# Start-up loads, basis and loop-weight splitting, and the start of the final node pass reordered in the two-layer RGCN kernel

A Trainium2 kernel in raw Bass, reviewed for correctness before it was run.

## The reference

~~~python
import numpy as np
import jax
import jax.numpy as jnp
def _softmax(x, axis=-1):
    return jax.nn.softmax(x, axis=axis)
def _gelu(x):
    return jax.nn.gelu(x, approximate=True)
def _silu(x):
    return jax.nn.silu(x)
def _sigmoid(x):
    return jax.nn.sigmoid(x)
def _layernorm(x, axis=-1, eps=1e-05):
    m = jnp.mean(x, axis=axis, keepdims=True)
    v = jnp.var(x, axis=axis, keepdims=True)
    return (x - m) / jnp.sqrt(v + eps)
def _scatter_add(tgt, idx, src, axis=0):
    return tgt.at[idx].add(src)
def _segment_sum(src, seg, n):
    return jax.ops.segment_sum(src, seg, n)
kernel_name = 'mk_gnn_preln_d1_gnn_r64_b369c9'
def setup_inputs(seed: int=0):
    np.random.seed(seed)
    _w = jnp.asarray
    def _rec_inputs():
        import jax
        import jax.numpy as jnp
        _gk = jax.random.key(seed)
        x = -2.321e-05 + 0.0625 * jax.random.normal(jax.random.fold_in(_gk, 1), (50000, 256), jnp.float32)
        src = jax.random.randint(jax.random.fold_in(_gk, 2), (12500,), 0, 50000, jnp.int32)
        dst = jnp.minimum((50000 * jax.random.uniform(jax.random.fold_in(_gk, 3), (12500,)) ** 2.0).astype(jnp.int32), 49999)
        _o = jnp.argsort(dst, stable=True)
        src = src[_o]
        dst = dst[_o]
        edge_type_240 = jax.random.randint(jax.random.fold_in(_gk, 12), (12500,), 0, 240, jnp.int32)
        edge_weight = jax.random.uniform(jax.random.fold_in(_gk, 13), (12500,), jnp.float32, 0.0, 0.999994)
        return (x, src, dst, edge_type_240, edge_weight)
    x, src, dst, edge_type_240, edge_weight = _rec_inputs()
    def _L0_gnn_setup():
        import jax, jax.numpy as jnp
        import numpy as np
        N = 50000
        R = 240
        D = 256
        B = 10
        E = 5000
        RATE = 0.1
        LN_EPS = 1e-05
        def _time_decay(etimes, current_time):
            td = jnp.maximum(current_time - etimes, 0.0)
            td = td / (td.max() + 1e-08)
            return jnp.exp(-RATE * td)[:, None]
        def _rgcn_layer(h, basis, comp, loop_w, bias, src, dst, etypes, enorm):
            hsrc = h[src]
            coef = comp[etypes]
            msg = jnp.zeros_like(hsrc)
            for b in range(basis.shape[0]):
                msg = msg + coef[:, b:b + 1] * (hsrc @ basis[b])
            msg = msg * enorm
            agg = jax.ops.segment_sum(msg, dst, num_segments=h.shape[0])
            return agg + bias + h @ loop_w
        key = jax.random.key(seed)
        ks = jax.random.split(key, 16)
        s = 1.0 / np.sqrt(D)
        return {'entity_emb': jax.random.normal(ks[0], (N, D), jnp.float32) * s, 'basis1': jax.random.normal(ks[1], (B, D, D), jnp.float32) * s, 'comp1': jax.random.normal(ks[2], (R, B), jnp.float32) * 0.3, 'loop_w1': jax.random.normal(ks[3], (D, D), jnp.float32) * s, 'bias1': jnp.zeros((D,), jnp.float32), 'basis2': jax.random.normal(ks[4], (B, D, D), jnp.float32) * s, 'comp2': jax.random.normal(ks[5], (R, B), jnp.float32) * 0.3, 'loop_w2': jax.random.normal(ks[6], (D, D), jnp.float32) * s, 'bias2': jnp.zeros((D,), jnp.float32), 'ln_g': jnp.ones((D,), jnp.float32), 'ln_b': jnp.zeros((D,), jnp.float32), 'etimes': jax.random.uniform(ks[7], (E,), jnp.float32), 'current_time': jnp.float32(1.0), 'src': jax.random.randint(ks[8], (E,), 0, N), 'dst': jax.random.randint(ks[9], (E,), 0, N), 'etypes': jax.random.randint(ks[10], (E,), 0, R)}
    _L0_gnn_all = _L0_gnn_setup()
    _L0_gnn_in = {k: v for k, v in _L0_gnn_all.items() if k in ('basis1', 'comp1', 'loop_w1', 'bias1', 'basis2', 'comp2', 'loop_w2', 'bias2', 'ln_g', 'ln_b', 'current_time')}
    del _L0_gnn_all
    return {'x': x, 'src': src, 'dst': dst, 'edge_type_240': edge_type_240, 'edge_weight': edge_weight, 'L0_gnn_basis1': _L0_gnn_in['basis1'], 'L0_gnn_comp1': _L0_gnn_in['comp1'], 'L0_gnn_loop_w1': _L0_gnn_in['loop_w1'], 'L0_gnn_bias1': _L0_gnn_in['bias1'], 'L0_gnn_basis2': _L0_gnn_in['basis2'], 'L0_gnn_comp2': _L0_gnn_in['comp2'], 'L0_gnn_loop_w2': _L0_gnn_in['loop_w2'], 'L0_gnn_bias2': _L0_gnn_in['bias2'], 'L0_gnn_ln_g': _L0_gnn_in['ln_g'], 'L0_gnn_ln_b': _L0_gnn_in['ln_b'], 'L0_gnn_current_time': _L0_gnn_in['current_time']}
def reference(x, src, dst, edge_type_240, edge_weight, L0_gnn_basis1, L0_gnn_comp1, L0_gnn_loop_w1, L0_gnn_bias1, L0_gnn_basis2, L0_gnn_comp2, L0_gnn_loop_w2, L0_gnn_bias2, L0_gnn_ln_g, L0_gnn_ln_b, L0_gnn_current_time):
    import jax
    import jax.numpy as jnp
    def _L0_gnn_ref(entity_emb, basis1, comp1, loop_w1, bias1, basis2, comp2, loop_w2, bias2, ln_g, ln_b, etimes, current_time, src, dst, etypes):
        import jax, jax.numpy as jnp
        import numpy as np
        N = 50000
        R = 240
        D = 256
        B = 10
        E = 5000
        RATE = 0.1
        LN_EPS = 1e-05
        def _time_decay(etimes, current_time):
            td = jnp.maximum(current_time - etimes, 0.0)
            td = td / (td.max() + 1e-08)
            return jnp.exp(-RATE * td)[:, None]
        def _rgcn_layer(h, basis, comp, loop_w, bias, src, dst, etypes, enorm):
            hsrc = h[src]
            coef = comp[etypes]
            msg = jnp.zeros_like(hsrc)
            for b in range(basis.shape[0]):
                msg = msg + coef[:, b:b + 1] * (hsrc @ basis[b])
            msg = msg * enorm
            agg = jax.ops.segment_sum(msg, dst, num_segments=h.shape[0])
            return agg + bias + h @ loop_w
        enorm = _time_decay(etimes, current_time)
        h_init = entity_emb
        h = h_init
        h = jax.nn.relu(_rgcn_layer(h, basis1, comp1, loop_w1, bias1, src, dst, etypes, enorm))
        h = jax.nn.relu(_rgcn_layer(h, basis2, comp2, loop_w2, bias2, src, dst, etypes, enorm))
        h = h + h_init
        mu = h.mean(-1, keepdims=True)
        var = ((h - mu) ** 2).mean(-1, keepdims=True)
        return (h - mu) * jax.lax.rsqrt(var + LN_EPS) * ln_g + ln_b
    h = jnp.maximum(_layernorm(x, axis=-1), 0.0)
    x = x + _L0_gnn_ref(h, L0_gnn_basis1, L0_gnn_comp1, L0_gnn_loop_w1, L0_gnn_bias1, L0_gnn_basis2, L0_gnn_comp2, L0_gnn_loop_w2, L0_gnn_bias2, L0_gnn_ln_g, L0_gnn_ln_b, edge_weight, L0_gnn_current_time, src, dst, edge_type_240)
    return x
_drawn_inputs = setup_inputs
def setup_inputs(seed=0):
    import zlib
    import numpy as np
    out = dict(_drawn_inputs(seed))
    spreads = {'L0_gnn_bias1': (0.0, 0.1),
     'L0_gnn_bias2': (0.0, 0.1),
     'L0_gnn_ln_g': (1.0, 0.2),
     'L0_gnn_ln_b': (0.0, 0.1)}
    factors = {}
    for name, (base, spread) in spreads.items():
        noise = np.random.default_rng([zlib.crc32(name.encode()), seed]).standard_normal(out[name].shape)
        drawn = base * np.exp(spread * noise) if base else spread * noise
        out[name] = jnp.asarray(drawn.astype(out[name].dtype))
    for name, factor in factors.items():
        out[name] = (out[name] * factor).astype(out[name].dtype)
    return out
~~~

## The kernel before

This version passed the check below.

Parts that the change does not touch are left out, as marked.

~~~python
from contextlib import ExitStack
import concourse.bass as bass
from concourse import mybir
ALU = mybir.AluOpType
ACT = mybir.ActivationFunctionType
AX = mybir.AxisListType
F32 = mybir.dt.float32
F32R = mybir.dt.float32r
I32 = mybir.dt.int32
RMAX = bass.bass_isa.ReduceOp.max
P = 128
LN_EPS = 1e-5
RATE = 0.1
def rgcn_kernel(nc, x, src, dst, edge_type, edge_time, basis1, comp1, loop_w1, bias1,
                basis2, comp2, loop_w2, bias2, ln_g, ln_b, current_time, out):
    N, D = x.shape
    E = src.shape[0]
    R, B = comp1.shape
    KH = D // P
    ET = -(-E // P)
    FULL = E // ET
    REST = E - FULL * ET
    TG = 4
    GR = TG * P
    NG = -(-N // GR)
    NQ = NG * TG // 2
    W2 = 2 * D
    NBK = B * D // W2
    assert NBK == 5
    CH = 2 * (NBK - 1)
    TA = 8
    TE = 4
    XS = 4
    ROW_PARTS = 8
    assert KH == 2 and W2 == 512 and B == 2 * NBK and NG % 2 == 0 and ET % 2 == 0
    assert FULL == P - 1 and E - FULL * ET > 0
    pre1 = nc.dram_tensor("pre1", (N + P, D), F32, kind="Internal").ap()
    agg2 = nc.dram_tensor("agg2", (N + P, D), F32, kind="Internal").ap()
    def base(g):
        return N - GR if isinstance(g, int) and g == NG - 1 else g * GR
    def rows(t, g):
        return t[bass.ds(base(g), GR), :].rearrange("(p j) d -> p (j d)", p=P)
    with ExitStack() as ctx:
        def sb(name, shape, dt=F32):
            return ctx.enter_context(nc.sbuf_tensor(name, shape, dt))
        def sem(name):
            return ctx.enter_context(nc.semaphore(name))
        ident = sb("ident", [P, P])
        tril = sb("tril", [P, P])
        ones_rows = sb("ones_rows", [P, P], F32R)
        bias_rows = sb("bias_rows", [P, W2], F32R)
        bias_raw = sb("bias_raw", [2, D])
        bias_hi = sb("bias_hi", [2, D])
        bias_hr = sb("bias_hr", [2, D], F32R)
# ... lines 55 to 93 left out
        msg = ag[:, 1, 0:2 * D].rearrange("p (s d) -> p s d", s=2)
        magg = ag[:, 1, 2 * D:4 * D].rearrange("p (s d) -> p s d", s=2)
        msg_hi = sb("msg_hi", [P, 2, D], F32R)
        msg_lo = sb("msg_lo", [P, 2, D], F32R)
# ... lines 98 to 106 left out
        def carve(at, n):
            return spot[:, at * W2:(at + n) * W2].rearrange("p (s w) -> p s w", w=W2)
        h0, v, y, yg, xb = carve(0, 2), carve(2, 4), carve(6, 2), carve(8, 4), carve(12, 4)
        cst = sb("cst", [P, 2, 6])
        cmv = sb("cmv", [P, 2, 2, 2])
        cstd = sb("cstd", [P, 2, 2])
        cnr = sb("cnr", [P, 2, 2, 2])
        psT = [ctx.enter_context(nc.psum_tensor(f"psT{i}", [P, W2], F32)) for i in range(2)]
        psM = [ctx.enter_context(nc.psum_tensor(f"psM{i}", [P, W2], F32)) for i in range(NBK)]
        psS = ctx.enter_context(nc.psum_tensor("psS", [P, W2], F32))
        s_w = sem("s_w")
        s_pool_go = sem("s_pool_go")
        s_dve_go = sem("s_dve_go")
        s_small = sem("s_small")
        s_edges = sem("s_edges")
        s_dst_row = sem("s_dst_row")
        s_clear = sem("s_clear")
        s_const = sem("s_const")
        s_pool = sem("s_pool")
        s_loop_hi = sem("s_loop_hi")
        s_loop_lo = sem("s_loop_lo")
        s_bias = sem("s_bias")
        s_bias_hi = sem("s_bias_hi")
        s_basis_raw = sem("s_basis_raw")
        s_basis_hi = [sem(f"s_basis_hi{l}") for l in range(2)]
        s_basis_lo = [sem(f"s_basis_lo{l}") for l in range(2)]
        s_td = sem("s_td")
        s_tmax = sem("s_tmax")
# ... lines 135 to 178 left out
        def after(eng, s, count):
            if not isinstance(count, int) or count > 0:
                eng.wait_ge(s, count)
        def ran(i, n):
            return not isinstance(i, int) or 0 <= i < n
        def looped(eng, first, trips, late, body):
            for it in range(first, 1):
                body(it)
            with eng.Fori(1, trips - late) as it:
                body(it)
            for it in range(trips - late, trips):
                body(it)
        def node_loop(eng, body):
            looped(eng, -1, NQ // TA + 2, 3, body)
        def edge_loop(eng, body):
            looped(eng, -1, ET // TE + 1, 2, body)
        block = ctx.enter_context(nc.Block())
        def flat(v):
            return v.rearrange("(a n) -> a n", a=1)
        @block.sync
        def _(sp):
            sp.dma_start(loop_raw[:, 0], loop_w1.rearrange("(k p) n -> p k n", p=P)).then_inc(s_w, 16)
            sp.dma_start(loop_raw[:, 1], loop_w2.rearrange("(k p) n -> p k n", p=P)).then_inc(s_w, 16)
            for r in range(2):
                sp.dma_start(bias_raw[r:r + 1, :], flat(bias1)).then_inc(s_small, 16)
            sp.dma_start(ctime[:, :], flat(current_time).to_broadcast([P, 1])).then_inc(s_small, 16)
            for j in range(2):
                sp.dma_start(g_bc[:, j, :], flat(ln_g).to_broadcast([P, D])).then_inc(s_small, 16)
                sp.dma_start(b_bc[:, j, :], flat(ln_b).to_broadcast([P, D])).then_inc(s_small, 16)
            def load_x(it):
                for k in range(XS):
                    g = XS * it + k
                    if not ran(g, NG):
                        continue
                    after(sp, a_zd, 2 * g - 2 * XS + 2)
                    after(sp, a_za, 2 * g - 2 * XS + 2)
                    sp.dma_start(xg[:, k], rows(x, g)).then_inc(a_x[k], 16)
            def load_lists():
                for j in range(TG):
                    sp.dma_start(agg_init[:, j, :], flat(bias2).to_broadcast([P, D])).then_inc(s_agg_init, 16)
                sp.wait_ge(s_clear, 5)
                for t, v in ((src_i, src), (type_i, edge_type), (dst_i, dst), (etime, edge_time)):
                    sp.dma_start(t[0:FULL, :], v[0:FULL * ET].rearrange("(p t) -> p t", t=ET)).then_inc(s_edges, 16)
                    sp.dma_start(t[FULL:P, 0:REST], flat(v[FULL * ET:E])).then_inc(s_edges, 16)
            def load_dst_row(part):
                a, b = part * E // ROW_PARTS, (part + 1) * E // ROW_PARTS
                sp.dma_start(dst_row[:, :, :].rearrange("q p t -> q (p t)")[:, a:b],
                             flat(dst)[:, a:b].to_broadcast([P, b - a])).then_inc(s_dst_row, 16)
            def load_basis(basis):
                for kh in range(KH):
                    sp.dma_start(basis_raw[:, kh], basis[:, kh * P:(kh + 1) * P, :].rearrange("b p n -> p b n")
                                 ).then_inc(s_basis_raw, 16)
            load_x(0)
            load_lists()
            with sp.Fori(1, 5) as it:
                load_x(it)
            load_basis(basis1)
            for it in range(5, 5 + ROW_PARTS):
                load_x(it)
                load_dst_row(it - 5)
            with sp.Fori(5 + ROW_PARTS, NG // XS) as it:
                load_x(it)
            load_x(NG // XS)
            sp.wait_ge(s_agg_init, 16 * TG)
            with sp.Fori(0, NG - 1) as g:
                sp.wait_ge(e[0]["hi"], g + 1)
                sp.dma_start(rows(agg2, g), agg_init[:, :, :].rearrange("p j d -> p (j d)")).then_inc(s_agg, 16)
            sp.wait_ge(s_agg, 16 * (NG - 1))
            sp.dma_start(rows(agg2, NG - 1), agg_init[:, :, :].rearrange("p j d -> p (j d)")).then_inc(s_agg, 16)
            sp.wait_ge(s_basis_hi[0], KH)
            sp.wait_ge(s_basis_lo[0], KH)
            load_basis(basis2)
            def load_c(it):
                for k in range(XS):
                    g = XS * it + k
                    if not ran(g, NG):
                        continue
                    s = k % 2
                    after(sp, c_tr, 2 * g - 2)
                    sp.dma_start(zg[:, s], rows(pre1, g)).then_inc(c_p[s], 16)
                    after(sp, c_xb, 2 * g - 2 * XS + 2)
                    after(sp, c_h0, 2 * g - 2 * XS + 2)
                    sp.dma_start(xg[:, k], rows(x, g)).then_inc(c_x[k], 16)
                    if isinstance(g, int) and g == 0:
                        sp.wait_ge(e[1]["scat"], 16 * ET)
                    after(sp, c_mm, 2 * g - 2)
                    sp.dma_start(ag[:, s], rows(agg2, g)).then_inc(c_a[s], 16)
            sp.wait_ge(e[0]["scat"], 16 * ET)
            load_c(0)
            with sp.Fori(1, NG // XS) as it:
                load_c(it)
            load_c(NG // XS)
            sp.wait_ge(c_out[0], 16 * (NG // 2))
            sp.wait_ge(c_out[1], 16 * (NG // 2))
        @block.gpsimd
        def _(pool):
            pool.memset(ident[:], 0.0).then_inc(s_pool, 1)
            pool.memset(tril[:], 1.0).then_inc(s_pool, 1)
            pool.memset(ones_rows[:].bitcast(F32), 0.0).then_inc(s_pool, 1)
            pool.wait_ge(s_pool, 3)
            pool.affine_select(out=ident[:], in_=ident[:], compare_op=ALU.not_equal, fill=1.0, base=0,
                               pattern=[[-1, P]], channel_multiplier=1).then_inc(s_const, 1)
            pool.affine_select(out=tril[:], in_=tril[:], compare_op=ALU.is_gt, fill=0.0, base=0,
# ... lines 282 to 291 left out
            pool.iota(spare[:], pattern=[[0, ET]], base=N, channel_multiplier=1,
                      allow_small_or_imprecise_dtypes=True).then_inc(s_dst, 1)
            pool.wait_ge(s_dst, 1)
            for t in (pre1, agg2):
                pool.dma_start(t[N:N + P, :], zero_row[:]).then_inc(s_dummy, 16)
            pool.wait_ge(s_edges, 16 * 8)
            pool.tensor_copy(src_type[:, :, 0], src_i[:]).then_inc(s_pool, 1)
            pool.tensor_copy(src_type[:, :, 1], type_i[:]).then_inc(s_pool, 1)
            pool.wait_ge(s_pool, 5)
            pool.wait_ge(s_td, 3)
            pool.partition_all_reduce(tmax[:, 1:2], tmax[:, 0:1], P, RMAX).then_inc(s_tmax, 1)
            for l in range(2):
                el = e[l]
                table = x if l == 0 else pre1
                comp = comp1 if l == 0 else comp2
                target = pre1 if l == 0 else agg2
                if l == 0:
                    pool.wait_ge(s_dummy, 32)
                else:
                    pool.wait_ge(e[0]["scat"], 16 * ET)
                    pool.wait_ge(e[0]["cw"], ET)
                    pool.wait_ge(e[0]["tr"], ET)
# ... lines 314 to 328 left out
                def scatter(t, s):
# ... lines 330 to 338 left out
                    pool.indirect_dma_start(out=target[:, :],
                                            out_offset=bass.IndirectOffsetOnAxis(ap=sidx[:, s, :], axis=0),
                                            in_=magg[:, s], in_offset=None, compute_op=ALU.add
                                            ).then_inc(el["scat"], 16)
                def edges(it):
                    for k in range(TE):
# ... lines 345 to 350 left out
            def nodes_c(it):
                for k in range(TA):
                    q = TA * it + k - 3
                    if ran(q, NQ):
                        h = (k - 3) % 2
                        if h == 0:
                            pool.wait_ge(c_x[(k - 3) // 2 % XS], 16 * (it + 1 + (k - 3) // TA))
                        after(pool, c_o, q - 3)
                        pool.tensor_tensor(xb[:, (k - 3) % 4], xg[:, (k - 3) // 2 % XS, h * W2:(h + 1) * W2],
                                           b_bc[:, :, :].rearrange("p j d -> p (j d)"), ALU.add).then_inc(c_xb, 1)
                        pool.wait_ge(c_y, q + 1)
                        pool.tensor_tensor(yg[:, (k - 3) % 4], y[:, h],
                                           g_bc[:, :, :].rearrange("p j d -> p (j d)"), ALU.mult).then_inc(c_yg, 1)
            node_loop(pool, nodes_c)
        @block.tensor
        def _(pe):
            pe.wait_ge(s_const, 5)
            pe.wait_ge(s_bias, 2)
            pe.wait_ge(s_loop_hi, 1)
            pe.wait_ge(s_loop_lo, 1)
            def transposes(bank, tile, done):
                n = tile.shape[1] // P
                for i in range(n):
                    last = pe.transpose(psT[bank][:, i * P:(i + 1) * P], tile[:, i * P:(i + 1) * P], ident[:])
                last.then_inc(done, 1)
            def node_products(layer, b, done):
                for j in range(2):
                    o = psM[b][:, j * D:(j + 1) * D]
                    for kh in range(KH):
                        c = (j * KH + kh) * P
                        for h, w in ((hi, loop_hi), (hi, loop_lo), (lo, loop_hi)):
                            last = pe.matmul(o, h[:, b, c:c + P], w[:, layer, kh, :], start=False,
                                             stop=(j == 1 and kh == KH - 1 and h is lo), skip_group_check=True)
                last.then_inc(done, 1)
            def nodes_a(it):
                for k in range(TA):
                    q = TA * it + k
                    if ran(q + 1, NQ):
                        pe.wait_ge(a_zd, q + 2)
                        pe.wait_ge(a_za, q + 2)
                        after(pe, a_hi, q)
                        after(pe, a_lo, q)
                        h = (k + 1) % 2
                        transposes(h, zg[:, (k + 1) // 2 % 2, h * W2:(h + 1) * W2], a_tr)
                    if ran(q, NQ):
                        after(pe, a_ev, q - 1)
                        pe.wait_ge(a_hi, q + 1)
                        pe.wait_ge(a_lo, q + 1)
                        pe.matmul(psM[k % 2][:], ones_rows[:], bias_rows[:], start=True, stop=False, skip_group_check=True)
                        node_products(0, k % 2, a_mm)
            def nodes_c(it):
                for k in range(TA):
                    q = TA * it + k
                    if ran(q + 1, NQ):
                        h, s = (k + 1) % 2, (k + 1) // 2 % 2
                        if h == 0:
                            pe.wait_ge(c_p[s], 16 * (2 * it + (k + 1) // 4 + 1))
                        after(pe, c_hi, q)
                        after(pe, c_lo, q)
                        transposes(h, zg[:, s, h * W2:(h + 1) * W2], c_tr)
                    if ran(q, NQ):
                        h, s = k % 2, k // 2 % 2
                        if h == 0:
                            pe.wait_ge(c_a[s], 16 * (2 * it + k // 4 + 1))
                        after(pe, c_v, q - 1)
                        pe.matmul(psM[h][:], ident[:], ag[:, s, h * W2:(h + 1) * W2], start=True, stop=False,
                                  skip_group_check=True)
                        pe.wait_ge(c_hi, q + 1)
                        pe.wait_ge(c_lo, q + 1)
                        node_products(1, h, c_mm)
            node_loop(pe, nodes_a)
            for l in range(2):
                el = e[l]
                def transpose_edges(t, s, turn):
                    if l == 0:
                        pe.wait_ge(el["z"], t + 1)
                    else:
                        pe.wait_ge(el["row"][s], 16 * (turn + 1))
                    transposes(s % 2, xe[:, s], el["tr"])
                def combine_duplicates(t, s):
                    pe.wait_ge(el["same"], t + 1)
                    pe.wait_ge(el["mhi"], t + 1)
                    after(pe, el["magg"], t)
                    pe.matmul(psS[:, 0:D], same[:, s], msg_hi[:, s], start=True, stop=False)
                    pe.wait_ge(el["mlo"], t + 1)
                    pe.matmul(psS[:, 0:D], same[:, s], msg_lo[:, s], start=False, stop=True).then_inc(el["smm"], 1)
                if l == 0:
                    pe.wait_ge(a_ev, NQ)
                else:
                    pe.wait_ge(e[0]["magg"], ET)
                def edges(it):
                    for k in range(TE):
                        t = TE * it + k
                        for b in range(NBK):
                            if ran(t, ET):
                                if b == 0:
                                    if isinstance(t, int) and t == 0:
                                        pe.wait_ge(s_basis_hi[l], KH)
                                        pe.wait_ge(s_basis_lo[l], KH)
                                    pe.wait_ge(el["hi"], t + 1)
                                    pe.wait_ge(el["lo"], t + 1)
                                    after(pe, el["init"], 2 * t)
                                else:
                                    after(pe, el["comb"], CH * (t - 1) + 2 * b)
                                n = 0
                                for kh in range(KH):
                                    for h, w in ((hi, basis_hi), (hi, basis_lo), (lo, basis_hi)):
                                        last = pe.matmul(psM[b][:], h[:, k % 2, kh * P:(kh + 1) * P],
                                                         w[:, kh, b * W2:(b + 1) * W2], start=(n == 0), stop=(n == 3 * KH - 1))
                                        n += 1
                                last.then_inc(el["mm"], 1)
                            if b == 1 and ran(t + 1, ET):
                                transpose_edges(t + 1, (k + 1) % TE, it + (k + 1) // TE)
                            if b == 3 and ran(t - 1, ET):
                                combine_duplicates(t - 1, (k - 1) % 2)
                edge_loop(pe, edges)
            pe.wait_ge(e[1]["magg"], ET)
            node_loop(pe, nodes_c)
        @block.scalar
        def _(act):
            act.wait_ge(s_w, 32)
            act.activation(loop_hi[:], loop_raw[:], ACT.Copy).then_inc(s_loop_hi, 1)
            act.wait_ge(s_small, 16 * 7)
            act.activation(bias_hr[:], bias_raw[:], ACT.Copy).then_inc(s_bias_hi, 1)
            act.wait_ge(s_const, 5)
            def split_hi(s, w, done):
                act.activation(hi[:, s, 0:w], psT[s][:, 0:w], ACT.Relu).then_inc(done, 1)
            def nodes_a(it):
                for k in range(TA):
                    q = TA * it + k
                    if ran(q - 1, NQ):
                        h, s = (k - 1) % 2, (k - 1) // 2 % 2
                        if h == 0:
                            after(act, a_out[s], 16 * (2 * it + (k - 1) // 4))
                        act.wait_ge(a_mm, q)
                        act.activation(og[:, s, h * W2:(h + 1) * W2], psM[h][:], ACT.Copy).then_inc(a_ev, 1)
                    if ran(q + 1, NQ):
                        act.wait_ge(a_tr, q + 2)
                        after(act, a_mm, q)
                        split_hi((k + 1) % 2, W2, a_hi)
                    if ran(q + 2, NQ):
                        act.wait_ge(a_nmr, 4 * it + (k + 2) // 2 + 1)
                        after(act, a_tr, q - 1)
                        h, s = k % 2, (k + 2) // 2
                        o = h * W2 + D
                        c = bass.ds(4 * TG * it + TG * s + 2 * h + 1, 1)
                        act.activation(zg[:, s % 2, o:o + D], xg[:, s % XS, o:o + D], ACT.Identity,
                                       bias=nmr[:, c], scale=rstd[:, c]).then_inc(a_za, 1)
                    if k % 2 == 0 and ran(4 * it + k // 2 + 2, NG):
                        g = 4 * it + k // 2 + 2
                        act.wait_ge(a_mv, g + 1)
                        after(act, a_rstd, g - 1)
                        act.activation(std[:, k // 2 % 2], mv[:, k // 2 % 2, :, 1], ACT.Sqrt, bias=eps[:]).then_inc(a_std, 1)
                    if k % 2 == 0 and ran(4 * it + k // 2 - 1, NG):
                        g = 4 * it + k // 2 - 1
                        s = (k // 2 - 1) % 2
                        act.wait_ge(a_ev, 2 * g + 2)
                        if isinstance(g, int) and g == NG - 1:
                            act.wait_ge(a_out[0], 16 * (NG // 2))
                        act.dma_start(rows(pre1, g), og[:, s]).then_inc(a_out[s], 16)
            def decay_edges():
                act.wait_ge(s_td, 6)
                act.activation(decay[:], etime[:], ACT.Exp, scale=-RATE).then_inc(s_exp, 1)
            def split_basis(l):
                for kh in range(KH):
                    act.activation(basis_hi[:, kh], basis_raw[:, kh], ACT.Copy).then_inc(s_basis_hi[l], 1)
            nodes_a(-1)
            nodes_a(0)
            with act.Fori(1, NQ // TA - 1) as it:
                nodes_a(it)
            decay_edges()
            act.wait_ge(s_basis_raw, 16 * KH)
            split_basis(0)
            nodes_a(NQ // TA - 1)
            nodes_a(NQ // TA)
            for l in range(2):
                el = e[l]
                def std_e(t):
                    act.wait_ge(el["mv"], t + 1)
                    act.activation(estd[:], emv[:, 1:2], ACT.Sqrt, bias=eps[:]).then_inc(el["std"], 1)
                def start_e(t, s):
                    act.wait_ge(el["cw"], t + 1)
                    after(act, el["msg"], t - 1)
                    act.wait_ge(el["mm"], NBK * t + 1)
                    for j in range(2):
                        act.activation(acc[:, s, j], psM[0][:, j * D:(j + 1) * D], ACT.Copy, scale=cw[:, s, j:j + 1]
                                       ).then_inc(el["init"], 1)
                def hi_e(t, s):
# ... lines 539 to 541 left out
                def magg_e(t, s):
                    act.wait_ge(el["smm"], t + 1)
                    after(act, el["scat"], 16 * (t - 1))
                    act.activation(magg[:, s], psS[:, 0:D], ACT.Copy).then_inc(el["magg"], 1)
                if l == 1:
                    act.wait_ge(s_basis_raw, 2 * 16 * KH)
                    act.wait_ge(e[0]["mm"], NBK * ET)
                    split_basis(1)
                def edges(it):
                    for k in range(TE):
# ... lines 552 to 554 left out
                        if ran(t - 1, ET):
                            s = (k - 1) % 2
                            act.wait_ge(el["msg"], t)
                            after(act, el["smm"], t - 2)
                            act.activation(msg_hi[:, s], msg[:, s], ACT.Copy).then_inc(el["mhi"], 1)
                        if ran(t + 1, ET):
                            hi_e(t + 1, (k + 1) % 2)
# ... lines 562 to 566 left out
            def nodes_c(it):
                for k in range(TA):
# ... lines 569 to 574 left out
                    if ran(q - 2, NQ):
                        act.wait_ge(c_mv, q - 1)
                        after(act, c_rstd, q - 3)
                        act.activation(cstd[:, k % 2], cmv[:, k % 2, :, 1], ACT.Sqrt, bias=eps[:]).then_inc(c_std, 1)
                    if ran(q + 1, NQ):
                        act.wait_ge(c_tr, q + 2)
                        after(act, c_mm, q)
                        split_hi((k + 1) % 2, W2, c_hi)
                    if ran(q, NQ):
                        if k % 2 == 0:
                            act.wait_ge(c_x[k // 2], 16 * (it + 1))
                        after(act, c_v, q - 1)
                        h0_c(0)
                        h0_c(1).then_inc(c_h0, 1)
                    if ran(q - 3, NQ):
                        s = (k - 3) % 2
                        act.wait_ge(c_nmr, q - 2)
                        after(act, c_yg, q - 4)
                        for j in range(2):
                            last = act.activation(y[:, s, j * D:(j + 1) * D], v[:, (k - 3) % 4, j * D:(j + 1) * D],
                                                  ACT.Identity, bias=cnr[:, s, 1, j:j + 1], scale=cnr[:, s, 0, j:j + 1])
                        last.then_inc(c_y, 1)
                    if k % 2 == 1 and ran(4 * it + k // 2 - 3, NG):
                        g, s = 4 * it + k // 2 - 3, (k // 2 - 3) % 2
                        act.wait_ge(c_o, 2 * g + 2)
                        if isinstance(g, int) and g == NG - 1:
                            act.wait_ge(c_out[0], 16 * (NG // 2))
                        act.dma_start(rows(out, g), og[:, s]).then_inc(c_out[s], 16)
            node_loop(act, nodes_c)
        @block.vector
        def _(dve):
            dve.wait_ge(s_loop_hi, 1)
            dve.tensor_tensor(loop_lo[:], loop_raw[:], loop_hi[:].bitcast(F32), ALU.subtract).then_inc(s_loop_lo, 1)
            dve.wait_ge(s_bias_hi, 1)
            dve.wait_ge(s_const, 5)
            dve.tensor_tensor(bias_lo[:], bias_raw[:], bias_hr[:].bitcast(F32), ALU.subtract).then_inc(s_bias_hi, 1)
            dve.wait_ge(s_bias_hi, 2)
            dve.tensor_scalar(bias_hi[:], bias_lo[:], ident[0:2, 1:2], None, ALU.mult).then_inc(s_bias_hi, 1)
            dve.wait_ge(s_bias_hi, 3)
            for j in range(2):
                dve.scalar_tensor_tensor(out=bias_rows[0:2, j * D:(j + 1) * D], in0=bias_hr[:].bitcast(F32),
                                         scalar=ident[0:2, 0:1], in1=bias_hi[:], op0=ALU.mult, op1=ALU.add).then_inc(s_bias, 1)
            def split_lo(s, w, done):
                dve.scalar_tensor_tensor(out=lo[:, s, 0:w], in0=psT[s][:, 0:w], scalar=0.0, in1=hi[:, s, 0:w].bitcast(F32),
                                         op0=ALU.max, op1=ALU.subtract).then_inc(done, 1)
            def nodes_a(it):
                for k in range(TA):
                    q = TA * it + k
                    g = 4 * it + k // 2 + 2
                    if k % 2 == 1 and ran(g, NG):
                        c = bass.ds(g * TG, TG)
                        dve.wait_ge(a_std, g + 1)
                        dve.reciprocal(rstd[:, c], std[:, k // 2 % 2]).then_inc(a_rstd, 1)
                    if ran(q + 2, NQ):
                        h, s = k % 2, (k + 2) // 2
                        dve.wait_ge(a_nmr, 4 * it + s + 1)
# ... lines 631 to 635 left out
                    if k % 2 == 1 and ran(g, NG):
                        dve.wait_ge(a_rstd, g + 1)
                        dve.scalar_tensor_tensor(out=nmr[:, c], in0=mv[:, k // 2 % 2, :, 0], scalar=-1.0, in1=rstd[:, c],
                                                 op0=ALU.mult, op1=ALU.mult).then_inc(a_nmr, 1)
                    if k % 2 == 0 and ran(g, NG):
                        dve.wait_ge(a_st, g + 1)
                        after(dve, a_nmr, g - 1)
                        dve.sem_inc(s_dve_go, 1)
                        for j in range(TG):
                            last = dve.bn_aggr(mv[:, k // 2 % 2, j], st[:, j])
                        last.then_inc(a_mv, 1)
                    if ran(q + 1, NQ):
                        dve.wait_ge(a_hi, q + 2)
                        split_lo((k + 1) % 2, W2, a_lo)
                    g = 4 * it + k // 2 + 3
                    if ran(g, NG):
                        if k % 2 == 0:
                            dve.wait_ge(a_x[(k // 2 + 3) % XS], 16 * (it + 1 + (k // 2 + 3) // XS))
                            after(dve, a_mv, g)
                        for j in range(2 * (k % 2), 2 * (k % 2) + 2):
                            last = dve.bn_stats(st[:, j], xg[:, (k // 2 + 3) % XS, j * D:(j + 1) * D])
                        if k % 2 == 1:
                            last.then_inc(a_st, 1)
            def prepare_edges():
                dve.wait_ge(s_edges, 16 * 8)
                dve.wait_ge(s_dst_row, 16 * ROW_PARTS)
                dve.wait_ge(s_small, 16 * 7)
                dve.tensor_scalar(decay[:], etime[:], -1.0, ctime[:], ALU.mult, ALU.add).then_inc(s_td, 1)
                dve.wait_ge(s_td, 1)
                dve.tensor_scalar(decay[:], decay[:], 0.0, None, ALU.max).then_inc(s_td, 1)
                dve.wait_ge(s_td, 2)
                dve.tensor_reduce(tmax[:, 0:1], decay[:], AX.X, ALU.max).then_inc(s_td, 1)
                dve.wait_ge(s_tmax, 1)
                dve.tensor_scalar(tmax[:, 2:3], tmax[:, 1:2], 1e-8, None, ALU.add).then_inc(s_td, 1)
                dve.wait_ge(s_td, 4)
                dve.reciprocal(tmax[:, 3:4], tmax[:, 2:3]).then_inc(s_td, 1)
# ... lines 672 to 675 left out
                dve.wait_ge(s_td, 7)
                dve.tensor_tensor(spare[:], spare[:], dst_f[:], ALU.subtract).then_inc(s_td, 1)
            def split_basis(l):
                for kh in range(KH):
                    dve.wait_ge(s_basis_hi[l], kh + 1)
                    dve.tensor_tensor(basis_lo[:, kh], basis_raw[:, kh], basis_hi[:, kh].bitcast(F32),
                                      ALU.subtract).then_inc(s_basis_lo[l], 1)
            nodes_a(-1)
            nodes_a(0)
            with dve.Fori(1, NQ // TA - 1) as it:
                nodes_a(it)
            prepare_edges()
            split_basis(0)
            nodes_a(NQ // TA - 1)
            nodes_a(NQ // TA)
            dve.wait_ge(s_td, 8)
            dve.wait_ge(s_exp, 1)
            for l in range(2):
                el = e[l]
                def measure_e(t, s, turn):
                    dve.wait_ge(el["row"][s], 16 * (turn + 1))
                    after(dve, el["mv"], t)
# ... lines 698 to 717 left out
                def lo_messages(t, s):
                    dve.wait_ge(el["mhi"], t + 1)
                    dve.tensor_tensor(msg_lo[:, s], msg[:, s], msg_hi[:, s].bitcast(F32), ALU.subtract).then_inc(el["mlo"], 1)
                def weigh(t, s, slot, turn):
                    dve.wait_ge(el["coef"][slot], 16 * (turn + 1))
# ... lines 723 to 799 left out
            def nodes_c(it):
                for k in range(TA):
                    q = TA * it + k
                    if ran(q - 1, NQ):
                        dve.wait_ge(c_h0, q)
                        after(dve, c_y, q - 4)
                        dve.wait_ge(c_mm, q)
                        dve.scalar_tensor_tensor(out=v[:, (k - 1) % 4], in0=psM[(k - 1) % 2][:], scalar=0.0,
                                                 in1=h0[:, (k - 1) % 2], op0=ALU.max, op1=ALU.add).then_inc(c_v, 1)
                    if ran(q - 2, NQ):
                        b = k % 2
# ... lines 811 to 813 left out
                    if ran(q + 1, NQ):
                        dve.wait_ge(c_hi, q + 2)
                        split_lo((k + 1) % 2, W2, c_lo)
                    if ran(q - 2, NQ):
# ... lines 818 to 820 left out
                    if ran(q - 1, NQ):
                        dve.wait_ge(c_v, q)
                        after(dve, c_mv, q - 1)
                        for j in range(2):
                            last = dve.bn_stats(cst[:, j], v[:, (k - 1) % 4, j * D:(j + 1) * D])
                        last.then_inc(c_st, 1)
                    if ran(q - 5, NQ):
                        h, s = (k - 5) % 2, (k - 5) // 2 % 2
                        if h == 0:
                            after(dve, c_out[s], 16 * (2 * it + (k - 5) // 4))
                        dve.wait_ge(c_xb, q - 4)
                        dve.wait_ge(c_yg, q - 4)
                        dve.tensor_tensor(og[:, s, h * W2:(h + 1) * W2], yg[:, (k - 5) % 4], xb[:, (k - 5) % 4],
                                          ALU.add).then_inc(c_o, 1)
                    if ran(q - 1, NQ):
# ... lines 836 to 838 left out
                        for j in range(2):
                            last = dve.bn_aggr(cmv[:, (k - 1) % 2, j], cst[:, j])
                        last.then_inc(c_mv, 1)
            node_loop(dve, nodes_c)
_INS = ['x', 'src', 'dst', 'edge_type_240', 'edge_weight', 'L0_gnn_basis1', 'L0_gnn_comp1', 'L0_gnn_loop_w1',
        'L0_gnn_bias1', 'L0_gnn_basis2', 'L0_gnn_comp2', 'L0_gnn_loop_w2', 'L0_gnn_bias2', 'L0_gnn_ln_g',
        'L0_gnn_ln_b', 'L0_gnn_current_time']
def kernel(**inputs):
# ... lines 847 to 852 left out
    for name in _INS:
# ... lines 854 to 857 left out
        args.append(nc.dram_tensor(f"in_{name}_dram", a.shape, _mybir.dt.from_np(a.dtype), kind="ExternalInput").ap())
    shape = inputs['x'].shape
    out = nc.dram_tensor("out_0_dram", shape, _mybir.dt.from_np(_np.dtype('float32')), kind="ExternalOutput").ap()
# ... lines 861 to 864 left out
~~~

## The change

The version shortens the start-up and the gaps between phases. The first tile of `x` is requested before the weights, layer 2's loop weights are split later, and the first basis is split in the middle of the first node pass, with its low part computed on GpSimd. In the final node pass the loop-weight products now come first and open the PSUM group, and the aggregated messages are added last by the identity matmul. The first loads of `pre1` and `x` can run under layer 2's edge work, and the Sqrt activation table is preloaded at two points.

~~~diff
--- before.py
+++ after.py
@@ -30,8 +30,9 @@
     CH = 2 * (NBK - 1)
     TA = 8
     TE = 4
     XS = 4
+    LATE = 8
     ROW_PARTS = 8
     assert KH == 2 and W2 == 512 and B == 2 * NBK and NG % 2 == 0 and ET % 2 == 0
     assert FULL == P - 1 and E - FULL * ET > 0
     pre1 = nc.dram_tensor("pre1", (N + P, D), F32, kind="Internal").ap()
@@ -113,9 +114,10 @@
         cnr = sb("cnr", [P, 2, 2, 2])
         psT = [ctx.enter_context(nc.psum_tensor(f"psT{i}", [P, W2], F32)) for i in range(2)]
         psM = [ctx.enter_context(nc.psum_tensor(f"psM{i}", [P, W2], F32)) for i in range(NBK)]
         psS = ctx.enter_context(nc.psum_tensor("psS", [P, W2], F32))
-        s_w = sem("s_w")
+        s_w = [sem(f"s_w{l}") for l in range(2)]
+        s_bias_raw = sem("s_bias_raw")
         s_pool_go = sem("s_pool_go")
         s_dve_go = sem("s_dve_go")
         s_small = sem("s_small")
         s_edges = sem("s_edges")
@@ -196,24 +198,27 @@
         def flat(v):
             return v.rearrange("(a n) -> a n", a=1)
         @block.sync
         def _(sp):
-            sp.dma_start(loop_raw[:, 0], loop_w1.rearrange("(k p) n -> p k n", p=P)).then_inc(s_w, 16)
-            sp.dma_start(loop_raw[:, 1], loop_w2.rearrange("(k p) n -> p k n", p=P)).then_inc(s_w, 16)
-            for r in range(2):
-                sp.dma_start(bias_raw[r:r + 1, :], flat(bias1)).then_inc(s_small, 16)
-            sp.dma_start(ctime[:, :], flat(current_time).to_broadcast([P, 1])).then_inc(s_small, 16)
-            for j in range(2):
-                sp.dma_start(g_bc[:, j, :], flat(ln_g).to_broadcast([P, D])).then_inc(s_small, 16)
-                sp.dma_start(b_bc[:, j, :], flat(ln_b).to_broadcast([P, D])).then_inc(s_small, 16)
+            def load_weights(l, loop_w):
+                sp.dma_start(loop_raw[:, l], loop_w.rearrange("(k p) n -> p k n", p=P)).then_inc(s_w[l], 16)
+            def load_small():
+                sp.dma_start(ctime[:, :], flat(current_time).to_broadcast([P, 1])).then_inc(s_small, 16)
+                for j in range(2):
+                    sp.dma_start(g_bc[:, j, :], flat(ln_g).to_broadcast([P, D])).then_inc(s_small, 16)
+                    sp.dma_start(b_bc[:, j, :], flat(ln_b).to_broadcast([P, D])).then_inc(s_small, 16)
             def load_x(it):
                 for k in range(XS):
                     g = XS * it + k
                     if not ran(g, NG):
                         continue
                     after(sp, a_zd, 2 * g - 2 * XS + 2)
                     after(sp, a_za, 2 * g - 2 * XS + 2)
                     sp.dma_start(xg[:, k], rows(x, g)).then_inc(a_x[k], 16)
+                    if isinstance(g, int) and g == 0:
+                        load_weights(0, loop_w1)
+                        for r in range(2):
+                            sp.dma_start(bias_raw[r:r + 1, :], flat(bias1)).then_inc(s_bias_raw, 16)
             def load_lists():
                 for j in range(TG):
                     sp.dma_start(agg_init[:, j, :], flat(bias2).to_broadcast([P, D])).then_inc(s_agg_init, 16)
                 sp.wait_ge(s_clear, 5)
@@ -228,16 +233,18 @@
                 for kh in range(KH):
                     sp.dma_start(basis_raw[:, kh], basis[:, kh * P:(kh + 1) * P, :].rearrange("b p n -> p b n")
                                  ).then_inc(s_basis_raw, 16)
             load_x(0)
+            load_small()
+            load_weights(1, loop_w2)
             load_lists()
-            with sp.Fori(1, 5) as it:
+            with sp.Fori(1, 4) as it:
                 load_x(it)
             load_basis(basis1)
-            for it in range(5, 5 + ROW_PARTS):
+            for it in range(4, 4 + ROW_PARTS):
                 load_x(it)
-                load_dst_row(it - 5)
-            with sp.Fori(5 + ROW_PARTS, NG // XS) as it:
+                load_dst_row(it - 4)
+            with sp.Fori(4 + ROW_PARTS, NG // XS) as it:
                 load_x(it)
             load_x(NG // XS)
             sp.wait_ge(s_agg_init, 16 * TG)
             with sp.Fori(0, NG - 1) as g:
@@ -247,25 +254,36 @@
             sp.dma_start(rows(agg2, NG - 1), agg_init[:, :, :].rearrange("p j d -> p (j d)")).then_inc(s_agg, 16)
             sp.wait_ge(s_basis_hi[0], KH)
             sp.wait_ge(s_basis_lo[0], KH)
             load_basis(basis2)
+            def load_pre(g, s):
+                after(sp, c_tr, 2 * g - 2)
+                sp.dma_start(zg[:, s], rows(pre1, g)).then_inc(c_p[s], 16)
+            def load_x_again(g, k):
+                after(sp, c_xb, 2 * g - 2 * XS + 2)
+                after(sp, c_h0, 2 * g - 2 * XS + 2)
+                sp.dma_start(xg[:, k], rows(x, g)).then_inc(c_x[k], 16)
+            def load_agg(g, s):
+                after(sp, c_mm, 2 * g - 2)
+                sp.dma_start(ag[:, s], rows(agg2, g)).then_inc(c_a[s], 16)
             def load_c(it):
                 for k in range(XS):
                     g = XS * it + k
-                    if not ran(g, NG):
-                        continue
-                    s = k % 2
-                    after(sp, c_tr, 2 * g - 2)
-                    sp.dma_start(zg[:, s], rows(pre1, g)).then_inc(c_p[s], 16)
-                    after(sp, c_xb, 2 * g - 2 * XS + 2)
-                    after(sp, c_h0, 2 * g - 2 * XS + 2)
-                    sp.dma_start(xg[:, k], rows(x, g)).then_inc(c_x[k], 16)
-                    if isinstance(g, int) and g == 0:
-                        sp.wait_ge(e[1]["scat"], 16 * ET)
-                    after(sp, c_mm, 2 * g - 2)
-                    sp.dma_start(ag[:, s], rows(agg2, g)).then_inc(c_a[s], 16)
+                    if ran(g, NG):
+                        load_pre(g, k % 2)
+                        load_x_again(g, k)
+                        load_agg(g, k % 2)
             sp.wait_ge(e[0]["scat"], 16 * ET)
-            load_c(0)
+            for g in range(2):
+                load_pre(g, g)
+                load_x_again(g, g)
+            for g in range(2, XS):
+                load_x_again(g, g)
+            sp.wait_ge(e[1]["scat"], 16 * ET)
+            for g in range(XS):
+                load_agg(g, g % 2)
+                if g + 2 < XS:
+                    load_pre(g + 2, g % 2)
             with sp.Fori(1, NG // XS) as it:
                 load_c(it)
             load_c(NG // XS)
             sp.wait_ge(c_out[0], 16 * (NG // 2))
@@ -297,8 +315,12 @@
             pool.wait_ge(s_edges, 16 * 8)
             pool.tensor_copy(src_type[:, :, 0], src_i[:]).then_inc(s_pool, 1)
             pool.tensor_copy(src_type[:, :, 1], type_i[:]).then_inc(s_pool, 1)
             pool.wait_ge(s_pool, 5)
+            for kh in range(KH):
+                pool.wait_ge(s_basis_hi[0], kh + 1)
+                pool.tensor_tensor(basis_lo[:, kh], basis_raw[:, kh], basis_hi[:, kh].bitcast(F32), ALU.subtract
+                                   ).then_inc(s_basis_lo[0], 1)
             pool.wait_ge(s_td, 3)
             pool.partition_all_reduce(tmax[:, 1:2], tmax[:, 0:1], P, RMAX).then_inc(s_tmax, 1)
             for l in range(2):
                 el = e[l]
@@ -364,25 +386,24 @@
             node_loop(pool, nodes_c)
         @block.tensor
         def _(pe):
             pe.wait_ge(s_const, 5)
-            pe.wait_ge(s_bias, 2)
-            pe.wait_ge(s_loop_hi, 1)
-            pe.wait_ge(s_loop_lo, 1)
             def transposes(bank, tile, done):
                 n = tile.shape[1] // P
                 for i in range(n):
                     last = pe.transpose(psT[bank][:, i * P:(i + 1) * P], tile[:, i * P:(i + 1) * P], ident[:])
                 last.then_inc(done, 1)
-            def node_products(layer, b, done):
+            def node_products(layer, b, fresh):
                 for j in range(2):
                     o = psM[b][:, j * D:(j + 1) * D]
                     for kh in range(KH):
                         c = (j * KH + kh) * P
                         for h, w in ((hi, loop_hi), (hi, loop_lo), (lo, loop_hi)):
-                            last = pe.matmul(o, h[:, b, c:c + P], w[:, layer, kh, :], start=False,
-                                             stop=(j == 1 and kh == KH - 1 and h is lo), skip_group_check=True)
-                last.then_inc(done, 1)
+                            last = pe.matmul(o, h[:, b, c:c + P], w[:, layer, kh, :], start=fresh,
+                                             stop=(layer == 0 and j == 1 and kh == KH - 1 and h is lo),
+                                             skip_group_check=True)
+                            fresh = False
+                return last
             def nodes_a(it):
                 for k in range(TA):
                     q = TA * it + k
                     if ran(q + 1, NQ):
@@ -395,10 +416,14 @@
                     if ran(q, NQ):
                         after(pe, a_ev, q - 1)
                         pe.wait_ge(a_hi, q + 1)
                         pe.wait_ge(a_lo, q + 1)
+                        if isinstance(q, int) and q == 0:
+                            pe.wait_ge(s_bias, 2)
+                            pe.wait_ge(s_loop_hi, 1)
+                            pe.wait_ge(s_loop_lo, 1)
                         pe.matmul(psM[k % 2][:], ones_rows[:], bias_rows[:], start=True, stop=False, skip_group_check=True)
-                        node_products(0, k % 2, a_mm)
+                        node_products(0, k % 2, False).then_inc(a_mm, 1)
             def nodes_c(it):
                 for k in range(TA):
                     q = TA * it + k
                     if ran(q + 1, NQ):
@@ -409,16 +434,16 @@
                         after(pe, c_lo, q)
                         transposes(h, zg[:, s, h * W2:(h + 1) * W2], c_tr)
                     if ran(q, NQ):
                         h, s = k % 2, k // 2 % 2
+                        after(pe, c_v, q - 1)
+                        pe.wait_ge(c_hi, q + 1)
+                        pe.wait_ge(c_lo, q + 1)
+                        node_products(1, h, True)
                         if h == 0:
                             pe.wait_ge(c_a[s], 16 * (2 * it + k // 4 + 1))
-                        after(pe, c_v, q - 1)
-                        pe.matmul(psM[h][:], ident[:], ag[:, s, h * W2:(h + 1) * W2], start=True, stop=False,
-                                  skip_group_check=True)
-                        pe.wait_ge(c_hi, q + 1)
-                        pe.wait_ge(c_lo, q + 1)
-                        node_products(1, h, c_mm)
+                        pe.matmul(psM[h][:], ident[:], ag[:, s, h * W2:(h + 1) * W2], start=False, stop=True,
+                                  skip_group_check=True).then_inc(c_mm, 1)
             node_loop(pe, nodes_a)
             for l in range(2):
                 el = e[l]
                 def transpose_edges(t, s, turn):
@@ -467,11 +492,14 @@
             pe.wait_ge(e[1]["magg"], ET)
             node_loop(pe, nodes_c)
         @block.scalar
         def _(act):
-            act.wait_ge(s_w, 32)
-            act.activation(loop_hi[:], loop_raw[:], ACT.Copy).then_inc(s_loop_hi, 1)
-            act.wait_ge(s_small, 16 * 7)
+            act.preload_act_table(ACT.Sqrt)
+            def split_loop(l):
+                act.wait_ge(s_w[l], 16)
+                act.activation(loop_hi[:, l], loop_raw[:, l], ACT.Copy).then_inc(s_loop_hi, 1)
+            split_loop(0)
+            act.wait_ge(s_bias_raw, 32)
             act.activation(bias_hr[:], bias_raw[:], ACT.Copy).then_inc(s_bias_hi, 1)
             act.wait_ge(s_const, 5)
             def split_hi(s, w, done):
                 act.activation(hi[:, s, 0:w], psT[s][:, 0:w], ACT.Relu).then_inc(done, 1)
@@ -515,13 +543,19 @@
                 for kh in range(KH):
                     act.activation(basis_hi[:, kh], basis_raw[:, kh], ACT.Copy).then_inc(s_basis_hi[l], 1)
             nodes_a(-1)
             nodes_a(0)
-            with act.Fori(1, NQ // TA - 1) as it:
+            with act.Fori(1, LATE) as it:
+                nodes_a(it)
+            act.wait_ge(s_basis_raw, 16 * KH)
+            for kh in range(KH):
+                act.activation(basis_hi[:, kh], basis_raw[:, kh], ACT.Copy).then_inc(s_basis_hi[0], 1)
+                nodes_a(LATE + kh)
+            with act.Fori(LATE + KH, NQ // TA - 1) as it:
                 nodes_a(it)
             decay_edges()
-            act.wait_ge(s_basis_raw, 16 * KH)
-            split_basis(0)
+            split_loop(1)
+            act.preload_act_table(ACT.Sqrt)
             nodes_a(NQ // TA - 1)
             nodes_a(NQ // TA)
             for l in range(2):
                 el = e[l]
@@ -602,10 +636,12 @@
                         act.dma_start(rows(out, g), og[:, s]).then_inc(c_out[s], 16)
             node_loop(act, nodes_c)
         @block.vector
         def _(dve):
-            dve.wait_ge(s_loop_hi, 1)
-            dve.tensor_tensor(loop_lo[:], loop_raw[:], loop_hi[:].bitcast(F32), ALU.subtract).then_inc(s_loop_lo, 1)
+            def split_loop(l):
+                dve.wait_ge(s_loop_hi, l + 1)
+                dve.tensor_tensor(loop_lo[:, l], loop_raw[:, l], loop_hi[:, l].bitcast(F32), ALU.subtract).then_inc(s_loop_lo, 1)
+            split_loop(0)
             dve.wait_ge(s_bias_hi, 1)
             dve.wait_ge(s_const, 5)
             dve.tensor_tensor(bias_lo[:], bias_raw[:], bias_hr[:].bitcast(F32), ALU.subtract).then_inc(s_bias_hi, 1)
             dve.wait_ge(s_bias_hi, 2)
@@ -658,9 +694,9 @@
                             last.then_inc(a_st, 1)
             def prepare_edges():
                 dve.wait_ge(s_edges, 16 * 8)
                 dve.wait_ge(s_dst_row, 16 * ROW_PARTS)
-                dve.wait_ge(s_small, 16 * 7)
+                dve.wait_ge(s_small, 16 * 5)
                 dve.tensor_scalar(decay[:], etime[:], -1.0, ctime[:], ALU.mult, ALU.add).then_inc(s_td, 1)
                 dve.wait_ge(s_td, 1)
                 dve.tensor_scalar(decay[:], decay[:], 0.0, None, ALU.max).then_inc(s_td, 1)
                 dve.wait_ge(s_td, 2)
@@ -684,9 +720,9 @@
             nodes_a(0)
             with dve.Fori(1, NQ // TA - 1) as it:
                 nodes_a(it)
             prepare_edges()
-            split_basis(0)
+            split_loop(1)
             nodes_a(NQ // TA - 1)
             nodes_a(NQ // TA)
             dve.wait_ge(s_td, 8)
             dve.wait_ge(s_exp, 1)
~~~

## The check

The check is the build for the chip, then a run in the instruction-level simulator with its race detector on. The run must end, and the outputs must be finite and agree with the reference within bounds. The ways it can end:

A. it passes
B. a data race: two accesses to the same memory (SBUF, PSUM or DRAM) that nothing orders, a PSUM bank conflict among them
C. a semaphore race: a wait that different increments can meet, or an increment or clear that is not ordered with a wait and can change what the wait sees
D. deadlock or hang: instructions wait on each other for ever, whether the build finds the cycle, the simulator stops, or the run times out
E. NaN or inf turns up in an output or on the way
F. wrong values: finite, but they differ from the reference by more than the check allows
G. a read of memory that was never written or still holds another tile's data, or an access out of bounds
H. the build refuses the kernel: no space, an operand or instruction that the hardware rules do not allow, or a check of the builder such as low-precision accumulation
I. the chip stops the program with an error

## The review, before the run

Sizes: ET = 98, NG = 98, NQ = 196, NQ // TA = 24, NG // XS = 24.

**PSUM group in `nodes_c` (most numerical risk).** `node_products(1, h, True)` sets start only on its first matmul, which writes columns 0:256 of `psM[h]`. The Trainium skill's PSUM page says such a start clears the written-bits of the whole 2 KiB bank on the quadrants written. The first j=1 matmul, with start=False, therefore overwrites columns 256:512 and does not add to stale data. The identity matmul then adds `ag` over all 512 columns and carries `c_mm`. `after(pe, c_v, q - 1)` now stands before the products, so the bank's last reader is done. For q = 0 and 1, `pe.wait_ge(e[1]["magg"], ET)` follows every edge read of `psM`, through msg, mhi and smm. Layer 0 passes False and keeps its bias matmul as the start.

**SP prologue of the last pass.** The order is pre0, x0, pre1, x1, x2, x3, wait scat[1], agg0, pre2, agg1, pre3, agg2, agg3.
- pre2 needs `c_tr` ≥ 2. PE reaches this before it needs any `ag`.
- pre3 needs `c_tr` ≥ 4, the transposes of q = 3. They come after q = 1 and need only agg0. agg1 is already issued when q = 2 waits on `c_a[1]`.
- agg2 needs `c_mm` ≥ 2 and agg3 needs `c_mm` ≥ 4. Both are met without later loads.
- PE's thresholds fit: `c_p[0]` ≥ 32 at q = 4, `c_a[1]` ≥ 32 at q = 6, `c_p[0]` ≥ 48 at q = 8 from `load_c(1)`.
- Each semaphore gets its next DMA only after the consumer has passed the earlier wait. No cycle is found.

**Early writes to `xg[:, 1:4]` and `zg[:, 1]`.** These now land during layer 2's edges. The visible aliases `msg` and `magg` lie in `ag[:, 1]`, and `ag` still waits for `e[1]["scat"]`. Earlier readers of `xg` and `zg` are ordered through `e[0]["scat"]`. Some allocations are not shown, so a hidden alias cannot be excluded.

**Basis split.** ScalarE runs trips 1..7, 8, 9, 10..22, 23, 24, so no trip is lost or repeated. At trip 8 it waits for `s_basis_raw` 32. SP issues `load_basis(basis1)` after `load_x(3)`, whose strictest wait is 24, so it is early enough. GpSimd waits for `s_basis_hi[0]`, which carries the DMA order with it. SP refills `basis_raw` only after both hi and lo counts reach KH. GpSimd's later `s_tmax` blocks DVE only in `prepare_edges`, after DVE's trip 22, and ScalarE's trips 8 and 9 do not need that. No cycle.

**Loop weights.** `s_loop_hi` and `s_loop_lo` go 1 then 2. PE never waits for 2, but both layer-2 splits precede trip 23 on their engines. PE later waits on `a_hi` and `a_lo` from that trip, and increments on one engine come in order. DVE's `split_loop(1)` waits for ScalarE's, which waits for `s_td` 6, already produced by DVE. Slices 0 and 1 do not overlap.

**Small loads.** `s_small` now has five DMAs, against a wait of 16 * 5. `s_bias_raw` has two, against 32. GpSimd reads `g_bc` and `b_bc` after `s_td` ≥ 3, which DVE raises after its `s_small` wait. PE's moved waits for `s_bias`, `s_loop_hi` and `s_loop_lo` fire at q = 0, before the first product. Beside their `zg` tile, the transposes ahead of them need only `ident`, guarded by `s_const`.

**SP trips.** 0, 1..3, 4..11 with the eight row parts, 12..23, 24: complete.

**Build.** GpSimd now writes float32r in `basis_lo`, and `preload_act_table` is new. DVE used the same operands for `basis_lo`, and every function still gets a valid table. These two calls cannot be checked from the code shown.

Least trust: the SP prologue's early loads, because of hidden aliases; then the new builder calls.

Chances: A 0.82, B 0.05, C 0.01, D 0.03, E 0.01, F 0.02, G 0.01, H 0.04, I 0.01.

Forecast: A.

## The result

The version passed the check.

## Which parts matter

Each of these was run through the same check:

- the change without its part at lines 254 to 370 (from `if not ran(g, NG):`) of the kernel before: deadlocked ("DeadlockException: Deadlock detected! / simulate(): machine quiescent with 9 timeline(s) still parked — deadlock: /   core 0 I-2059: parked on SemWait { wait: SyncWait { sync_type: semaphore, id: 118, ant_name: Some("s_basis_lo0"), wait_mode: sem_ge_imm, wait_value: Some(2), wait_reg: None }, receive_overhead_ns: 12 }")

## Why

The whole change passed. One run with a part left out decides one place. The rest below is read from the code and fits the pass, but was not run apart.

**Basis low half.** DVE's `split_basis(0)`, which stood between `prepare_edges()` and `nodes_a(NQ // TA - 1)`, is replaced by `split_loop(1)`. The new GpSimd loop after `pool.wait_ge(s_pool, 5)` is now the only printed code that raises `s_basis_lo[0]`, once for each of KH = 2 halves. The omitted part, starting at `if not ran(g, NG):` and ending before `def transposes`, contains that loop. Without it no printed code raises the count.

Two places in the printed code wait for 2. SP does so after its last `agg2` initialisation and before `load_basis(basis2)`. PE does so at t = 0 of the first edge pass. The run parked on `s_basis_lo0` with `wait_value: Some(2)`. This is a missing producer, not a cycle. The message does not name the engine. The other pieces of that part (SP prologue, PE's removed waits) were not tested separately.

In the full change GpSimd's wait is met. ScalarE splits one half before trip 8 and one before trip 9. SP issues `load_basis(basis1)` after `load_x(3)`, whose strictest wait is 2 * 15 - 6 = 24. DVE waits for GpSimd's `s_tmax` only in `prepare_edges`, after its trip 22, so no cycle arises.

**PSUM group in `nodes_c`.** `fresh = False` follows the first matmul, so one start opens each bank. The PSUM page of the Trainium skill says a start clears the written-bits of the whole bank on the quadrants written. The first product of j = 1 therefore overwrites columns 256:512, and the identity matmul with `start=False` adds to all 512. Had each j opened with its own start, the second would clear the bits of columns 0:256. The identity matmul would then overwrite those products with `ag` (not run). Moving `after(pe, c_v, q - 1)` ahead of the products keeps the previous reader of the bank out of the way.

**SP prologue.** `agg0` is issued before `load_pre(3, 1)`, which needs `c_tr` ≥ 4. PE makes the fourth transpose at q = 2, after finishing q = 0, whose identity matmul waits for `c_a[0]` ≥ 16. With pre3 placed ahead of agg0, SP would wait for PE's fourth transpose and PE for SP's agg0: deadlock (not run). `load_pre(2, 0)` needs only `c_tr` ≥ 2, reached before any `ag` is needed. All `agg2` loads stay behind `sp.wait_ge(e[1]["scat"], 16 * ET)`, which also protects `msg` and `magg` in `ag[:, 1]`.

**Split semaphores.** ScalarE now waits for one loop-weight DMA at a time, and each has its own `s_w[l]`. With one shared semaphore, a wait for 16 could be met by increments from both DMAs (not run). `s_bias_raw` collects two DMAs and is waited at 32; `s_small` collects five and is waited at 16 * 5.

**Layer-2 loop weights.** PE never waits for `s_loop_hi` or `s_loop_lo` at 2. Both second splits precede trip 23 on their engines, and PE waits for `a_hi` and `a_lo` of that trip before it reaches `nodes_c`. With a second split behind the last node trip, this chain would no longer cover it, and the order would rest on PE's later waits on the same engines, such as `c_hi` and `c_lo` before the layer-2 products (not run).

**Not settled.** Allocations left out could alias `xg` or `zg`, now written under layer 2's edges. The pass reports no race there, but the printed code does not show the reason. Whether the reordering saves time is not shown.

## On a chip

The simulator pass does not show how a chip rounds GpSimd's subtraction written into the float32r `basis_lo`, or whether the explicit `preload_act_table` calls agree with the table loads in the built program. The first rests on nothing shown; for the second, the ScalarE skill page says that a function missing from the active set gives wrong results without a fault, and that the compiler back end normally places a load before every activation that needs one.

## The review in hindsight

The forecast of A was right. It rested in part on counting the SP prologue load by load ("pre3 needs `c_tr` ≥ 4 ... They come after q = 1 and need only agg0") and by the PSUM step, which saw that a single start clears the bits of the whole bank.

On the basis split the review showed that the producer is reachable: "`load_basis(basis1)` after `load_x(3)`, whose strictest wait is 24, so it is early enough". It did not write out that DVE's `split_basis(0)` is gone, that GpSimd is therefore the only source of the two increments, or that PE waits for them as well at t = 0. The left-out run turned on exactly that count. This is an omission of a step, not a wrong conclusion.

The doubt it ranked first, hidden aliases under the early `xg` and `zg` loads, produced no race in the run. It was reasonable to keep it open, since the allocations are not printed.

## What to carry to other kernels

When work moves from one engine to another, list every wait on its semaphore and count the increments that remain: here one removed call left GpSimd as the only producer, and the run without the part that holds its loop parked on `s_basis_lo0`. When a PSUM group is reordered, check that the first matmul into each bank and quadrant carries the start and that no later matmul of the group does, because on trn2 a start clears the written-bits of the whole bank on the quadrants it writes. When one wait for several DMAs in flight together becomes separate waits, check that one DMA's increments cannot meet the wait meant for another; here each loop-weight load got its own semaphore.
